# Gated four-lag rotary attention layer with sign-weight feed-forward and residual

A Trainium2 kernel in Tile, and a series of changes to it. Each change is traced through the code, then its result is given.

The kernel normalises 2048 tokens, a block at a time, into the transposed buffer `xnT` and walks four blocks of 512 tokens and, inside each, eight pairs of heads. `step(p, b)` forms the queries, keys and lagged products of block `b + 1` while it forms the values, gates and output projection of block `b`. The tensor engine multiplies into a six-bank pool `mm` and two summing banks, the vector and scalar engines combine the results, and accumulating DMAs add partial sums in SBUF and DRAM. Tile orders accesses from the traced program and passes a slot on when its tile is released, and the `InOrder` wrappers `pe` and `dve` keep the instructions issued through them in program order. The pool `pre` runs the first block's feed-forward beside the first queries and keys, and `ffw` and `ff` hold the remaining feed-forward blocks.

## The inputs

The reference program's inputs, by name, type and shape:

~~~text
L0_attn_x: float32 [1, 2048, 512]
L0_attn_Wq: float32 [512, 2048]
L0_attn_Wk: float32 [512, 2048]
L0_attn_Wv: float32 [512, 2048]
L0_attn_Wz: float32 [512, 2048]
L0_attn_Wa: float32 [512, 16]
L0_attn_Wb: float32 [512, 16]
L0_attn_conv_q_w: float32 [2048, 4]
L0_attn_conv_k_w: float32 [2048, 4]
L0_attn_conv_v_w: float32 [2048, 4]
L0_attn_norm_w: float32 [2048]
L0_attn_Wout: float32 [2048, 512]
L0_ffn_up_weight: float32 [2048, 512]
L0_ffn_down_weight: float32 [512, 2048]
L0_ffn_up_scale: float32 [2048]
L0_ffn_down_scale: float32 [512]
L0_ffn_output_scale: float32 [1]
~~~

## The kernel

This version passes the check below.

~~~python
from contextlib import ExitStack
import numpy as np
import concourse.bass as bass
import concourse.tile as tile
from concourse import mybir
from concourse._compat import with_exitstack
from concourse.masks import make_identity
F32 = mybir.dt.float32
F32R = mybir.dt.float32r
AF = mybir.ActivationFunctionType
ALU = mybir.AluOpType
PSUM = bass.MemoryType.PSUM
P = 128
S = 2048
HID = 512
H = 16
D = 128
LAGS = 4
HALO = LAGS - 1
CH = H * D
KC = HID // P
NP = H // 2
TB = 512
NTB = S // TB
TC = TB // P
NT = S // P
LW = P // LAGS
FF = 2048
NFC = FF // P
ROPE_BASE = 1000000.0
EPS_LN = 1e-5
EPS_RMS = 1e-6
NORM_MIN = 1e-12
class InOrder:
    def __init__(self, tc, engine):
        self.tc, self.engine = tc, engine
    def __getattr__(self, op):
        def run(*args, **kwargs):
            return self.tc.keep_in_program_order(getattr(self.engine, op)(*args, **kwargs))
        return run
@with_exitstack
def recurrent_layer(ctx: ExitStack, tc: tile.TileContext, a: dict, out: bass.AP):
    nc = tc.nc
    pe, dve = InOrder(tc, nc.tensor), InOrder(tc, nc.vector)
    pool = InOrder(tc, nc.gpsimd)
    act = InOrder(tc, nc.scalar)
    loads = {"by": nc.sync}
    const = ctx.enter_context(tc.tile_pool(name="const", bufs=1))
    xnT = const.tile([P, KC, HALO + S], F32, name="xnT")
    ss_acc = const.tile([P, NT], F32, name="ss_acc")
    ident = const.tile([P, P], F32, name="ident")
    of_head = const.tile([P, NP, LW], F32, name="of_head")
    turns = const.tile([P, 4], F32, name="turns")
    w_ab = const.tile([P, KC, LW], F32, name="w_ab")
    no_ab = const.tile([LW, HALO], F32, name="no_ab")
    of_heads = const.tile([P, NP // 2, LW], F32, name="of_heads")
    ones = const.tile([P, LW], F32, name="ones")
    eps_ln = const.tile([P, 1], F32, name="eps_ln")
    eps_rms = const.tile([P, 1], F32, name="eps_rms")
    conv_w = const.tile([P, 3, NP, 2, LAGS], F32, name="conv_w")
    norm_w = const.tile([P, NP, 2], F32, name="norm_w")
    up_scale = const.tile([P, NFC], F32, name="up_scale")
    kept = {n: const.tile([P, NP, 2, HALO], F32, name=f"kept_{n}") for n in ("rq", "rk", "rv", "k", "v")}
    kept_r = const.tile([LW, HALO], F32, name="kept_r")
    dram = ctx.enter_context(tc.tile_pool(name="dram", bufs=1, space=bass.MemoryType.DRAM))
    s_dram = dram.tile([S, HID], F32, name="s_dram")
    ln_dram = [dram.tile([2, TB], F32, name=f"ln_dram{b}") for b in range(NTB)]
    ab_dram = dram.tile([LW, HALO + S], F32, name="ab_dram")
    ss_dram = dram.tile([NTB, TB], F32, name="ss_dram")
    signs_dram = {n: dram.tile([P, NFC, HID], F32R, name=f"{n}_signs") for n in ("up", "down")}
    f_dram = dram.tile([TB, HID], F32, name="f_dram")
    co_dram = [dram.tile([LAGS, LW, TB], F32, name=f"co_dram{b}") for b in range(NTB)]
    att = ctx.enter_context(ExitStack())
    mm = att.enter_context(tc.tile_pool(name="mm", bufs=6, space=PSUM))
    sums = att.enter_context(tc.tile_pool(name="sums", bufs=1, space=PSUM))
    qk = att.enter_context(ExitStack())
    qks = qk.enter_context(tc.tile_pool(name="qks", bufs=1))
    make_identity(nc, ident)
    nc.vector.memset(ones, 1.0)
    nc.vector.memset(eps_ln, EPS_LN)
    nc.vector.memset(eps_rms, EPS_RMS)
    nc.vector.memset(xnT[:, :, 0:HALO], 0.0)
    for n in kept:
        nc.gpsimd.memset(kept[n], 0.0)
    nc.gpsimd.memset(kept_r, 0.0)
    nc.gpsimd.memset(no_ab, 0.0)
    def small_loads():
        nc.sync.dma_start(conv_w, a["conv_w"])
        nc.sync.dma_start(w_ab, a["w_ab"])
        nc.sync.dma_start(ab_dram[:, 0:HALO], no_ab)
        nc.sync.dma_start(turns, a["turns"])
        nc.sync.dma_start(of_head, a["of_head"])
        nc.sync.dma_start(of_heads, a["of_heads"])
        nc.sync.dma_start(norm_w, a["norm_w"])
        nc.sync.dma_start(up_scale, a["up_scale"])
    gates = {}
    def first_layer_norm():
        mv = qks.tile([P, TC, 2], F32, tag="mv", name="mv0", bufs=2)
        rstd = qks.tile([P, TC], F32, tag="rstd", name="rstd0", bufs=2)
        x_in = qks.tile([P, TC, HID], F32, tag="pr", name="x_in0", bufs=2)
        def measure(c):
            st = qks.tile([P, 6], F32, tag="st", name=f"st{c}", bufs=2)
            dve.bn_stats(st, x_in[:, c, :])
            dve.bn_aggr(mv[:, c, :], st)
            one = slice(c, c + 1)
            act.activation(rstd[:, one], mv[:, one, 1], AF.Sqrt, bias=eps_ln)
        def normalise(c):
            one = slice(c, c + 1)
            dve.reciprocal(rstd[:, one], rstd[:, one])
            dve.tensor_scalar(
                x_in[:, c, :], x_in[:, c, :], mv[:, c, 0:1], rstd[:, one], ALU.subtract, ALU.mult
            )
        def transpose(c):
            tp = mm.tile([P, KC, P], F32, tag="mm", name=f"tp{c}")
            for k in range(KC):
                pe.transpose(tp[:, k, :], x_in[:, c, k * P : (k + 1) * P], ident)
            act.copy(xnT[:, :, HALO + c * P : HALO + (c + 1) * P], tp)
        for c in range(TC):
            nc.sync.dma_start(x_in[:, c, :], a["x"][c * P : (c + 1) * P, :])
        for half in range(2):
            for c in range(2 * half, 2 * half + 2):
                measure(c)
            for c in range(2 * half, 2 * half + 2):
                normalise(c)
        transpose(0)
        idle_work(TB // 2)
        transpose(1)
        idle_work(TB // 2)
        return lambda: (transpose(2), transpose(3))
    means = {}
    means = {}
    def statistics(b, c):
        if c == 0:
            means[b] = qks.tile([P, TC, 2], F32, tag="mv", name=f"mv{b}", bufs=2)
            nc.sync.dma_start(xnT[:, :, HALO + b * TB : HALO + (b + 1) * TB], a["xT"][b])
        t = b * TC + c
        x_in = qks.tile([P, HID], F32, tag="x_in", name=f"x_in{t}", bufs=1)
        nc.sync.dma_start(x_in, a["x"][t * P : (t + 1) * P, :])
        st = qks.tile([P, 6], F32, tag="st", name=f"st{t}", bufs=2)
        dve.bn_stats(st, x_in)
        dve.bn_aggr(means[b][:, c, :], st)
    def centre(b):
        mv = means.pop(b)
        ln = qks.tile([P, 2, TC], F32, tag="ln", name=f"ln{b}", bufs=2)
        nc.scalar.mul(ln[:, 0, :], mv[:, :, 0], -1.0)
        nc.scalar.activation(ln[:, 1, :], mv[:, :, 1], AF.Sqrt, bias=eps_ln)
        dve.reciprocal(ln[:, 1, :], ln[:, 1, :])
        for i in range(2):
            nc.sync.dma_start(ln_dram[b][i].rearrange("(c p) -> p c", p=P), ln[:, i, :])
        less = ln_dram[b][0:1].partition_broadcast(P)
        for k in range(KC):
            nc.gpsimd.dma_start(
                xnT[:, k : k + 1, HALO + b * TB : HALO + (b + 1) * TB], less, accum_op=ALU.add
            )
    def divide(b):
        rstd = qks.tile([P, TB], F32, tag="rq", name=f"rstd{b}", bufs=1)
        nc.sync.dma_start(rstd, ln_dram[b][1].partition_broadcast(P))
        at = xnT[:, :, HALO + b * TB : HALO + (b + 1) * TB]
        dve.tensor_tensor(at, at, rstd.unsqueeze(1).to_broadcast([P, KC, TB]), ALU.mult)
    def gate_products(b):
        chunks = mm.tile([P, TB], F32, tag="mm", name=f"ab{b}")
        for k in range(KC):
            pe.matmul(
                chunks[LW * k : LW * k + LW, :],
                w_ab[:, k, :],
                xnT[:, k, HALO + b * TB : HALO + (b + 1) * TB],
                start=True,
                stop=True,
                tile_position=(0, LW * k),
            )
        ab = qks.tile([P, TB], F32, tag="rk", name=f"ab_sb{b}", bufs=1)
        nc.scalar.copy(ab, chunks)
        to = ab_dram[:, HALO + b * TB : HALO + (b + 1) * TB]
        nc.gpsimd.dma_start(to, ab[0:LW, :])
        for k in range(1, KC):
            nc.gpsimd.dma_start(to, ab[LW * k : LW * k + LW, :], accum_op=ALU.add)
    def gate(b):
        g = qks.tile([P, TB], F32, tag="gate", name=f"gate{b}", bufs=1)
        other = qks.tile([P, TB], F32, tag="rk", name=f"gate_b{b}", bufs=1)
        for r in range(0, P, H):
            lo = HALO + b * TB - r // LW
            nc.sync.dma_start(g[r : r + H, :], ab_dram[0:H, lo : lo + TB])
            nc.sync.dma_start(other[r : r + H, :], ab_dram[H:, HALO + b * TB : HALO + (b + 1) * TB])
        dve.tensor_tensor(g, g, other, ALU.mult)
        nc.scalar.activation(g, g, AF.Sigmoid)
        gates[b] = g
    weights = {}
    def load(pool, n, p, b):
        w = pool.tile([P, KC, 2 * P], F32, tag="w", name=f"w{n}{p}_{b}", bufs=3)
        loads["by"].dma_start(w, a[f"w{n}"][p])
        weights[n] = w
    def with_halo(pool, name, tag, bufs, p, b):
        t = pool.tile([P, 2, HALO + TB], F32, tag=tag, name=f"{name}_{p}_{b}", bufs=bufs)
        nc.scalar.copy(t[:, :, 0:HALO], kept[name][:, p])
        return t
    def keep_halo(name, t, p, b):
        if b < NTB - 1:
            nc.scalar.copy(kept[name][:, p], t[:, :, TB : TB + HALO])
    def first_product(to, second_half):
        pps = [mm.tile([P, TB], F32, tag="mm", name=f"pq{j}_0_0") for j in range(2)]
        for lo in range(0, TB, TB // 2):
            for j in range(2):
                for k in range(KC):
                    pe.matmul(
                        pps[j][:, lo : lo + TB // 2],
                        weights["q"][:, k, j * P : (j + 1) * P],
                        xnT[:, k, HALO + lo : HALO + lo + TB // 2],
                        start=(k == 0),
                        stop=(k == KC - 1),
                    )
                if lo == j == 0:
                    second_half()
        for j in range(2):
            nc.scalar.activation(to[:, j, :], pps[j], AF.Silu)
    def project(n, p, b, to):
        if n == "q" and p == b == 0:
            first_product(to, second_half)
            return
        for j in range(2):
            pp = mm.tile([P, TB], F32, tag="mm", name=f"p{n}{j}_{p}_{b}")
            for k in range(KC):
                pe.matmul(
                    pp,
                    weights[n][:, k, j * P : (j + 1) * P],
                    xnT[:, k, HALO + b * TB : HALO + (b + 1) * TB],
                    start=(k == 0),
                    stop=(k == KC - 1),
                )
            nc.scalar.activation(to[:, j, :], pp, AF.Silu)
    def raw_of(pool, n, p, b, bufs=2):
        raw = with_halo(pool, f"r{n}", "raw", bufs, p, b)
        project(n, p, b, raw[:, :, HALO:])
        keep_halo(f"r{n}", raw, p, b)
        return raw
    def convolve(i, p, raw, to):
        for j in range(2):
            nc.scalar.mul(to[:, j, :], raw[:, j, HALO:], conv_w[:, i, p, j, LAGS - 1 : LAGS])
            for w in range(LAGS - 2, -1, -1):
                dve.scalar_tensor_tensor(
                    to[:, j, :],
                    raw[:, j, w : w + TB],
                    conv_w[:, i, p, j, w : w + 1],
                    to[:, j, :],
                    ALU.mult,
                    ALU.add,
                )
    banks = {}
    dots_due = []
    squares_due = []
    outputs_due = []
    def queries(p, b):
        if p or b:
            load(qks, "q", p, b)
        q = qks.tile([P, LAGS, 2, TB], F32, tag="q", name=f"q_{p}_{b}", bufs=1)
        q0 = q[:, LAGS - 1]
        convolve(0, p, raw_of(qks, "q", p, b), q0)
        return q
    def turn(q):
        q0, q1 = q[:, LAGS - 1], q[:, LAGS - 2]
        nc.scalar.mul(q1, q0, turns[:, 0:1])
        for j in range(2):
            dve.scalar_tensor_tensor(
                q1[:, j, :], q0[:, 1 - j, :], turns[:, 2 - j : 3 - j], q1[:, j, :], ALU.mult, ALU.add
            )
        for s in range(2, LAGS):
            at = LAGS - 1 - s
            dve.scalar_tensor_tensor(
                q[:, at], q[:, at + 1], turns[:, 3:4], q[:, at + 2], ALU.mult, ALU.subtract
            )
    def products(p, b, q, between=None, beside_k=None):
        n = f"_{p}_{b}"
        load(qks, "k", p, b)
        q0 = q[:, LAGS - 1]
        k = with_halo(qks, "k", "k", 1, p, b)
        raw = raw_of(qks, "k", p, b)
        if p % 2 == 0:
            sum_squares()
        convolve(1, p, raw, k[:, :, HALO:])
        keep_halo("k", k, p, b)
        if between:
            between()
        turn(q)
        if beside_k:
            beside_k()
        sq = [qks.tile([P, 2, TB], F32, tag=f"sq{j}", name=f"sq{j}" + n, bufs=2 - j) for j in range(2)]
        for j in range(2):
            nc.scalar.activation(sq[j][:, 0], q0[:, j], AF.Square)
            nc.scalar.activation(sq[j][:, 1], k[:, j, HALO:], AF.Square)
        nc.gpsimd.dma_start(sq[0], sq[1], accum_op=ALU.add)
        squares_due.append((p, sq[0]))
        def product(to, j, lo, hi):
            k0 = k[:, j, lo : lo + TB]
            k_lags = bass.AP(k0.tensor, k0.offset, [k0.ap[0], [1, hi - lo], k0.ap[1]])
            dve.tensor_tensor(to, q[:, lo:hi, j, :], k_lags, ALU.mult)
        pr = qks.tile([P, LAGS, TB], F32, tag="pr", name="pr0" + n, bufs=2)
        product(pr, 0, 0, LAGS)
        if not b or p % 2 == 0:
            pr1 = qks.tile([P, LAGS, TB], F32, tag="pr", name="pr1" + n, bufs=2)
            product(pr1, 1, 0, LAGS)
            if b:
                nc.gpsimd.dma_start(pr, pr1, accum_op=ALU.add)
            elif p < NP - 1:
                dve.tensor_tensor(pr, pr, pr1, ALU.add)
        else:
            product(q[:, :, 1], 1, 0, LAGS)
            if p == 1:
                nc.gpsimd.dma_start(pr, q[:, :, 1], accum_op=ALU.add)
            else:
                dve.tensor_tensor(pr, pr, q[:, :, 1], ALU.add)
        if not b:
            prs = [pr, pr1] if p == NP - 1 else [pr]
            dots_due.append([p, prs, of_head[:, p], p == NP - 1, True])
            return
        for h in range(0, P, D // 2):
            first, second = slice(h, h + D // 4), slice(h + D // 4, h + D // 2)
            if p % 2 == 0:
                nc.gpsimd.dma_start(pr[first], pr[second], accum_op=ALU.add)
            else:
                both = dots_due[-1][1][0]
                nc.gpsimd.dma_start(both[second], pr[first])
                nc.gpsimd.dma_start(both[second], pr[second], accum_op=ALU.add)
        if p % 2 == 0:
            dots_due.append([p, [pr], of_heads[:, p // 2], p == NP - 2, False])
        else:
            dots_due[-1][-1] = True
    def add(to, s, heads, src, start, stop):
        rows = to[LW * s : LW * s + LW, :]
        pe.matmul(rows, heads, src, start=start, stop=stop, tile_position=(0, LW * s))
    def sum_squares():
        if not squares_due:
            return
        if squares_due[0][0] == 0:
            banks["squares"] = sums.tile([P, TB], F32, tag="squares", name="squares")
        for p, sq in squares_due:
            for i in (1, 0):
                add(banks["squares"], 2 * (p % 2) + 1 - i, of_head[:, p], sq[:, i, :], p < 2, p >= NP - 2)
        squares_due.clear()
    def sum_dots():
        p, prs, heads, last, _ = dots_due.pop(0)
        if p == 0:
            banks["dots"] = sums.tile([P, TB], F32, tag="dots", name="dots")
        for pr in prs:
            for s in range(LAGS):
                src = pr[:, LAGS - 1 - s, :]
                add(banks["dots"], s, heads, src, p == 0, last and pr is prs[-1])
    def sums_of_o(b):
        so = mm.tile([P, TB], F32, tag="mm", name=f"so{b}")
        for j in range(2):
            add(so, j, ones, squares[b][:, j], True, True)
        row = vs.tile([P, HID], F32, tag="part", name=f"so_sb{b}", bufs=3)
        nc.scalar.copy(row[0 : 2 * LW], so[0 : 2 * LW])
        nc.gpsimd.dma_start(ss_dram[b : b + 1], row[0:1])
        nc.gpsimd.dma_start(ss_dram[b : b + 1], row[LW : LW + 1], accum_op=ALU.add)
    squares = {}
    rows = {}
    def norms(b):
        sqs = banks["squares"]
        r = qks.tile([P, HALO + TB], F32, tag="r", name=f"r{b}", bufs=1)[0 : 2 * LW]
        nc.scalar.copy(r[0:LW, 0:HALO], kept_r)
        sq2 = qks.tile([P, TB], F32, tag="rk", name=f"sq2{b}", bufs=1)[0 : 2 * LW]
        nc.scalar.copy(sq2, sqs[2 * LW :, :])
        norm = r[:, HALO:]
        dve.tensor_tensor(norm, sq2, sqs[0 : 2 * LW, :], ALU.add)
        dve.tensor_scalar_max(norm, norm, NORM_MIN * NORM_MIN)
        nc.scalar.activation(norm, norm, AF.Sqrt)
        rows[b] = r
    def norms_in_rows(b):
        r = rows[b]
        dve.reciprocal(r[:, HALO:], r[:, HALO:])
        if b < NTB - 1:
            nc.scalar.copy(kept_r, r[0:LW, TB : TB + HALO])
        rk = qks.tile([P, TB], F32, tag="rk", name=f"rk{b}", bufs=1)
        rq = qks.tile([P, TB], F32, tag="rq", name=f"rq{b}", bufs=1)
        for s in range(LAGS):
            at = slice(LW * s, LW * s + LW)
            nc.sync.dma_start(rq[at, :], r[LW :, HALO:])
            nc.sync.dma_start(rk[at, :], r[0:LW, HALO - s : HALO - s + TB])
        rows[b] = rk, rq
    def coefficients(b):
        dots = banks["dots"]
        rk, rq = rows.pop(b)
        dve.tensor_tensor(rq, rq, gates.pop(b), ALU.mult)
        dve.scalar_tensor_tensor(rk, dots, 1.0 / D**0.5, rk, ALU.mult, ALU.mult)
        dve.tensor_tensor(rk, rk, rq, ALU.mult)
        nc.sync.dma_start(co_dram[b].rearrange("s r t -> (s r) t"), rk)
    gated = {}
    def values(p, b, raw):
        v = with_halo(vs, "v", "v", 1, p, b)
        convolve(2, p, raw, v[:, :, HALO:])
        keep_halo("v", v, p, b)
        return v
    def load_wo(p, b):
        wo = vs.tile([P, 2, HID], F32, tag="wo", name=f"wo_{p}_{b}", bufs=3)
        loads["by"].dma_start(wo, a["wo"][p])
        return wo
    def gates_of_output(p, b):
        z = vs.tile([P, 2, TB], F32, tag="z", name=f"z_{p}_{b}", bufs=1)
        project("z", p, b, z)
        return z
    def weighted(p, b, v):
        n = f"_{p}_{b}"
        o = vs.tile([P, 2, TB], F32, tag="o", name="o" + n, bufs=1)
        for s in range(LAGS):
            if s % 2 == 0:
                bc = vs.tile([P, 2, TB], F32, tag="bc", name=f"bc{s}" + n, bufs=3)
                for h in range(2):
                    row = co_dram[b][s : s + 2, 2 * p + h, :]
                    loads["by"].dma_start(
                        bc[h * D // 2 : (h + 1) * D // 2], row.partition_broadcast(D // 2)
                    )
            b2 = bc[:, s % 2].unsqueeze(1).to_broadcast([P, 2, TB])
            v_s = v[:, :, HALO - s : HALO - s + TB]
            if s == 0:
                dve.tensor_tensor(o, v_s, b2, ALU.mult)
            else:
                te = vs.tile([P, 2, TB], F32, tag="te", name=f"te{s}" + n, bufs=2)
                dve.tensor_tensor(te, v_s, b2, ALU.mult)
                dve.tensor_tensor(o, o, te, ALU.add)
        if p == 0:
            squares[b] = vs.tile([P, 2, TB], F32, tag="ss", name=f"ss{b}", bufs=1)
            nc.scalar.activation(squares[b], o, AF.Square)
        else:
            o2 = vs.tile([P, 2, TB], F32, tag="o2", name="o2" + n, bufs=1)
            nc.scalar.activation(o2, o, AF.Square)
            pool.dma_start(squares[b], o2, accum_op=ALU.add)
        return o
    def gated_output(p, b, o, z, wo):
        oz = vs.tile([P, 2, TB], F32, tag="oz", name=f"oz_{p}_{b}", bufs=3)
        for j in range(2):
            dve.scalar_tensor_tensor(
                oz[:, j, :], o[:, j, :], norm_w[:, p, j : j + 1], z[:, j, :], ALU.mult, ALU.mult
            )
        gated[p] = oz, wo
        if p % 2 == 1:
            pairs = gated.pop(p - 1), gated.pop(p)
            outputs_due.append(lambda midway: output_projection(p, b, midway, *pairs))
        if p == NP - 1:
            outputs_due.append(lambda midway: sums_of_o(b))
    def output_projection(p, b, midway, *pairs):
        for c in range(TC):
            if midway and c == TC // 2:
                midway()
            po = mm.tile([P, HID], F32, tag="mm", name=f"po{c}_{p}_{b}")
            for i, (of, w) in enumerate(pairs):
                for j in range(2):
                    pe.matmul(
                        po,
                        of[:, j, c * P : (c + 1) * P],
                        w[:, j, :],
                        start=(i == 0 and j == 0),
                        stop=(i == 1 and j == 1),
                    )
            part = vs.tile([P, HID], F32, tag="part", name=f"part{c}_{p}_{b}", bufs=3)
            nc.scalar.copy(part, po)
            t = b * TC + c
            rows = s_dram[t * P : (t + 1) * P, :]
            if p == 1:
                nc.gpsimd.dma_start(rows, part)
            else:
                nc.gpsimd.dma_start(rows, part, accum_op=ALU.add)
    def output_projections(midway=None):
        if midway and not outputs_due:
            midway()
        while outputs_due:
            outputs_due.pop(0)(midway)
            midway = None
    first_due = []
    def step(p, b, beside_q=None, beside_k=None):
        at = b >= 0
        change = p == 0 and at
        q = queries(p, b + 1)
        if beside_q:
            beside_q()
        if change and b:
            sum_squares()
            norms(b)
        due = bool(dots_due) and dots_due[0][-1]
        if change and not b:
            def beside_k():
                norms(b)
                norms_in_rows(b)
        products(p, b + 1, q, (lambda: norms_in_rows(b)) if change and b else None, beside_k)
        if p == NP - 1 and b + 2 < NTB:
            gate_products(b + 2)
        if at:
            load(vs, "v", p, b)
            raw = raw_of(vs, "v", p, b, 1)
        if first_due:
            first_due.pop()()
        if at:
            v = values(p, b, raw)
        midway = sum_dots if due else None
        late = at and p == 2
        if not late:
            output_projections(midway)
        if change:
            coefficients(b)
        if at:
            load(vs, "z", p, b)
            wo = load_wo(p, b)
            z = gates_of_output(p, b)
            if late:
                output_projections(midway)
            out_of = lambda: gated_output(p, b, weighted(p, b, v), z, wo)
            if change:
                first_due.append(out_of)
            else:
                out_of()
        if p == 1 and at:
            gate(b + 1)
        if b + 2 < NTB:
            if p < TC:
                statistics(b + 2, p)
            if p == TC - 1:
                centre(b + 2)
            elif p == 5:
                divide(b + 2)
    still = qks.tile([P, 2, HALO + TB], F32, tag="raw", name="still", bufs=2)
    nc.vector.memset(still[:, 0, :], 0.0)
    unread = mm.tile([P, TB], F32, tag="mm", name="unread")
    def idle_work(n):
        pe.matmul(unread[:, 0:n], still[:, 0, 0:P], still[:, 0, 0:n], start=True, stop=True)
    for n in (TB, TB, TB // 2):
        idle_work(n)
    other_chunks = first_layer_norm()
    load(qks, "q", 0, 0)
    small_loads()
    def in_two_terms(pool, x, tag, bufs, shape, name):
        hi = pool.tile(shape, F32R, tag=f"{tag}_hi", name=f"{name}_hi", bufs=bufs)
        lo = pool.tile(shape, F32R, tag=f"{tag}_lo", name=f"{name}_lo", bufs=bufs)
        dve.tensor_copy(hi, x)
        dve.tensor_tensor(lo, x, hi, ALU.subtract)
        return hi, lo
    def tokens(b):
        return xnT[:, :, HALO + b * TB : HALO + (b + 1) * TB]
    def up_projection(ph, pool, f, b, up_f, xs):
        for k in range(KC):
            for i, term in enumerate(xs):
                pe.matmul(
                    ph,
                    up_f[:, k, :],
                    term[:, k, :],
                    start=(k == 0 and i == 0),
                    stop=(k == KC - 1 and i == 1),
                )
        hid = pool.tile([P, TB], F32, tag="hid", name=f"hid{f}_{b}", bufs=3)
        nc.scalar.activation(hid, ph, AF.Relu, scale=up_scale[:, f : f + 1])
        return in_two_terms(pool, hid, "hid", 5, [P, TB], f"hid{f}_{b}")
    G = 4
    with tc.tile_pool(name="pre", bufs=1, side="right") as pre:
        signs = {}
        def fetch(g, which):
            for f in range(G * g, G * g + G):
                raw = pre.tile([P, HID], F32, tag="raw", name=f"pre_{which}_raw{f}", bufs=4)
                src = a[which][f]
                nc.sync.dma_start(raw, src.rearrange("p k m -> p (k m)") if which == "up" else src)
                sign = pre.tile([P, HID], F32R, tag="sign", name=f"pre_{which}{f}", bufs=8)
                nc.scalar.activation(sign, raw, AF.Sign)
                nc.gpsimd.dma_start(signs_dram[which][:, f], sign)
                signs[which, f] = sign
        hids = {}
        def ups(lo, hi):
            for f in range(lo, hi):
                up_f = signs.pop(("up", f)).rearrange("p (k m) -> p k m", k=KC)
                ph = mm.tile([P, TB], F32, tag="mm", name=f"ph{f}")
                hids[f] = up_projection(ph, pre, f, 0, up_f, xs)
        def downs(g, lo, hi):
            for c in range(lo, hi):
                pf = mm.tile([P, HID], F32, tag="mm", name=f"pf{g}_{c}")
                for f in range(G * g, G * g + G):
                    for i, term in enumerate(hids[f]):
                        pe.matmul(
                            pf,
                            term[:, c * P : (c + 1) * P],
                            signs["down", f],
                            start=(f == G * g and i == 0),
                            stop=(f == G * g + G - 1 and i == 1),
                        )
                part = pre.tile([P, HID], F32, tag="part", name=f"f{g}_{c}", bufs=3)
                nc.scalar.copy(part, pf)
                to = f_dram[c * P : (c + 1) * P, :]
                if g == 0:
                    nc.gpsimd.dma_start(to, part)
                else:
                    nc.gpsimd.dma_start(to, part, accum_op=ALU.add)
        xs = None
        def second_half():
            nonlocal xs
            other_chunks()
            xs = in_two_terms(pre, tokens(0), "xs", 1, [P, KC, TB], "xs0")
        for p in range(NP):
            g = p // 2
            if p == 0:
                def first_ups():
                    fetch(0, "up")
                    ups(0, G)
                step(p, -1, None, first_ups)
            elif p % 2 == 0:
                step(p, -1, lambda: ups(G * g, G * g + 2), lambda: ups(G * g + 2, G * g + G))
            else:
                step(p, -1, lambda: downs(g, 0, 2), lambda: downs(g, 2, TC))
            if p < NP - 1:
                fetch((p + 1) // 2, "down" if p % 2 == 0 else "up")
            if p == 0:
                gate_products(0)
            elif p == 2:
                gate(0)
    vs = att.enter_context(tc.tile_pool(name="vs", bufs=1, side="right"))
    for b in range(NTB - 1):
        for p in range(NP):
            step(p, b)
    last = NTB - 1
    loads["by"] = InOrder(tc, nc.sync)
    load(vs, "v", 0, last)
    raw = raw_of(vs, "v", 0, last, 1)
    load(vs, "v", 1, last)
    load(vs, "z", 0, last)
    sum_squares()
    norms(last)
    norms_in_rows(last)
    v = values(0, last, raw)
    raw = raw_of(vs, "v", 1, last, 1)
    load(vs, "v", 2, last)
    wo = load_wo(0, last)
    z_weights = {0: weights["z"]}
    load(vs, "z", 1, last)
    z_weights[1] = weights["z"]
    sum_dots()
    coefficients(last)
    output_projections()
    qk.close()
    ffw = ctx.enter_context(tc.tile_pool(name="ffw", bufs=1))
    up = ffw.tile([P, NFC, HID], F32R, name="up")
    NFD = 4
    first_down = ffw.tile([P, NFD, HID], F32R, name="first_down")
    down_scale = ffw.tile([P, HID], F32, name="down_scale")
    out_scale = ffw.tile([P, 1], F32, name="out_scale")
    rms = ffw.tile([P, NT], F32, name="rms")
    def ups_ahead(f, ph):
        hids.append((1, f, up_projection(ph, ffw, f, 1, up_of(f), xs)))
    def up_of(f):
        return up[:, f].rearrange("p (k m) -> p k m", k=KC)
    v_weights = {}
    for p in range(NP + 1):
        if 1 < p < NP:
            weights["v"] = v_weights.pop(p)
            raw = raw_of(vs, "v", p, last, 1)
        if p:
            weights["z"] = z_weights.pop(p - 1)
            z = gates_of_output(p - 1, last)
        if p % 2 == 1:
            output_projections()
        if 1 < p < NP:
            load(vs, "z", p, last)
            z_weights[p] = weights["z"]
        if 0 < p < NP:
            v = values(p, last, raw)
        if p and p + 2 < NP:
            load(vs, "v", p + 2, last)
        if p + 2 < NP:
            v_weights[p + 2] = weights["v"]
        if p:
            gated_output(p - 1, last, o, z, wo)
        if p < NP:
            o = weighted(p, last, v)
        if 0 < p < NP:
            wo = load_wo(p, last)
        if p < NP:
            some = slice(2 * p, 2 * p + 2)
            pool.dma_start(up[:, some], signs_dram["up"][:, some])
        else:
            pool.dma_start(first_down, signs_dram["down"][:, 0:NFD])
        if p == 4:
            xs = in_two_terms(ffw, tokens(1), "xs", 1, [P, KC, TB], "xs1")
    hids = []
    for f in range(2):
        ups_ahead(f, mm.tile([P, TB], F32, tag="mm", name=f"ph{f}_1"))
    output_projections()
    nc.sync.dma_start(down_scale, a["down_scale"].partition_broadcast(P))
    nc.sync.dma_start(out_scale, a["out_scale"].partition_broadcast(P))
    nc.sync.dma_start(ss_acc, ss_dram.rearrange("b (c p) -> p (b c)", p=P))
    nc.scalar.activation(rms, ss_acc, AF.Sqrt, bias=eps_rms, scale=1.0 / CH)
    dve.reciprocal(rms, rms)
    att.close()
    with tc.tile_pool(name="ff", bufs=1, side="right") as ff, tc.tile_pool(
        name="ph", bufs=3, space=PSUM
    ) as phs, tc.tile_pool(name="pf", bufs=1, space=PSUM) as pfs:
        down = ff.tile([P, NFC - NFD, HID], F32R, name="down")
        for f in range(NFD, NFC, G):
            nc.gpsimd.dma_start(down[:, f - NFD : f - NFD + G], signs_dram["down"][:, f : f + G])
        def ends(b, banks=None):
            loaded = []
            for c in range(TC):
                t = b * TC + c
                rows = slice(t * P, (t + 1) * P)
                x = ff.tile([P, HID], F32, tag="x", name=f"x{t}", bufs=4)
                nc.sync.dma_start(x, a["x"][rows, :])
                y = ff.tile([P, HID], F32, tag="y", name=f"y{t}", bufs=4)
                nc.sync.dma_start(y, s_dram[rows, :])
                g = ff.tile([P, HID], F32, tag="g", name=f"g{t}", bufs=4)
                if not banks:
                    nc.sync.dma_start(g, f_dram[rows, :])
                loaded.append((rows, x, y, g))
            def scale(c):
                g = loaded[c][-1]
                dve.scalar_tensor_tensor(
                    g, banks[c] if banks else g, out_scale, down_scale, ALU.mult, ALU.mult
                )
            def silu(c):
                g = loaded[c][-1]
                nc.scalar.activation(g, g, AF.Silu)
            def by_y(c):
                _, _, y, g = loaded[c]
                t = b * TC + c
                dve.scalar_tensor_tensor(g, y, rms[:, t : t + 1], g, ALU.mult, ALU.mult)
            def plus_x(c):
                rows, x, _, g = loaded[c]
                dve.tensor_tensor(g, g, x, ALU.add)
                nc.sync.dma_start(out[rows, :], g)
            def gate(c):
                silu(c)
                by_y(c)
                plus_x(c)
            if b == last:
                return scale, silu, by_y, plus_x
            return scale, gate
        def down_projection(c, f, terms):
            for i, term in enumerate(terms):
                pe.matmul(
                    pf[c],
                    term[:, c * P : (c + 1) * P],
                    first_down[:, f] if f < NFD else down[:, f - NFD],
                    start=(f == 0 and i == 0),
                    stop=(f == NFC - 1 and i == 1),
                )
        for b in range(1, NTB):
            pf = [pfs.tile([P, HID], F32, name=f"pf{c}") for c in range(TC)]
            for f in range(2, NFC + 2):
                ub, uf = (b, f) if f < NFC else (b + 1, f - NFC)
                if uf == 0 and ub < NTB:
                    xs = ahead
                if ub < NTB:
                    ph = phs.tile([P, TB], F32, name="ph")
                    hids.append((ub, uf, up_projection(ph, ffw, uf, ub, up_of(uf), xs)))
                if b == 1 and f == 2:
                    scale, gate = ends(0)
                if b == 1 and f in (6, 8, 10, 12):
                    scale(f // 2 - 3)
                    gate(f // 2 - 3)
                if b > 1 and f < 2 + TC:
                    gate(f - 2)
                if f == NFC - 4 and b + 1 < NTB:
                    ahead = in_two_terms(
                        ff if b == 1 else ffw, tokens(b + 1), "xs", 1, [P, KC, TB], f"xs{b + 1}"
                    )
                if b == last and f >= NFC - 3:
                    continue
                _, df, terms = hids.pop(0)
                for c in range(TC):
                    down_projection(c, df, terms)
            if b == last:
                scale, silu, by_y, plus_x = ends(b, pf)
                n = len(hids)
                def downs(c, lo, hi):
                    for _, df, terms in hids[lo:hi]:
                        down_projection(c, df, terms)
                    if hi == n:
                        scale(c)
                        silu(c)
                downs(0, 0, n - 1)
                downs(1, 0, 2)
                downs(0, n - 1, n)
                downs(1, 2, n)
                by_y(0)
                plus_x(0)
                by_y(1)
                downs(2, 0, n)
                plus_x(1)
                by_y(2)
                downs(3, 0, n)
                plus_x(2)
                by_y(3)
                plus_x(3)
            else:
                scale, gate = ends(b, pf)
                for c in range(TC):
                    scale(c)
def _by_pairs(w):
    w = w.reshape(*w.shape[:-1], NP, 2, 2, D // 2)
    return np.swapaxes(w, -2, -3).reshape(*w.shape[:-4], NP, 2, P)
def _laid_out(i):
    a = {"x": i["L0_attn_x"].reshape(S, HID)}
    a["xT"] = a["x"].reshape(NTB, TB, KC, P).transpose(0, 3, 2, 1)
    for n in "qkvz":
        w = _by_pairs(i[f"L0_attn_W{n}"].reshape(KC, P, CH))
        a[f"w{n}"] = w.transpose(2, 1, 0, 3, 4).reshape(NP, P, KC, 2 * P)
    a["wo"] = _by_pairs(i["L0_attn_Wout"].T).transpose(1, 3, 2, 0)
    w_ab = np.concatenate([i[f"L0_attn_W{n}"] for n in "ab"], axis=1)
    a["w_ab"] = w_ab.reshape(KC, P, LW).transpose(1, 0, 2)
    conv = [_by_pairs(i[f"L0_attn_conv_{n}_w"].T) for n in "qkv"]
    a["conv_w"] = np.stack(conv).transpose(4, 0, 2, 3, 1)
    a["norm_w"] = _by_pairs(i["L0_attn_norm_w"]).transpose(2, 0, 1)
    a["up"] = i["L0_ffn_up_weight"].reshape(NFC, P, KC, P).transpose(0, 3, 2, 1)
    a["down"] = i["L0_ffn_down_weight"].T.reshape(NFC, P, HID)
    a["up_scale"] = i["L0_ffn_up_scale"].reshape(NFC, P).T
    a["down_scale"] = i["L0_ffn_down_scale"]
    a["out_scale"] = i["L0_ffn_output_scale"]
    return a
def _constants():
    f = np.float32
    inv = f(1.0) / f(ROPE_BASE) ** (np.arange(0, D, 2, dtype=f) / f(D))
    turn = np.tile(inv.astype(np.float64), 2)
    turns = np.stack([np.cos(turn), np.sin(turn), -np.sin(turn), 2 * np.cos(turn)], axis=1)
    row = np.arange(LW) % H
    half = np.arange(P) // 64
    of_head = (row[None, None, :] == 2 * np.arange(NP)[None, :, None] + half[:, None, None])
    second = np.arange(P) % 64 // 32
    head = 4 * np.arange(NP // 2)[None, :] + (2 * second + half)[:, None]
    of_heads = row[None, None, :] == head[:, :, None]
    return {
        "of_heads": of_heads.astype(f),
        "turns": turns.astype(f),
        "of_head": of_head.astype(f),
    }
def kernel(**inputs):
    import concourse.bacc as bacc
    from concourse.bass_utils import run_bass_kernel_spmd
    inputs = {n: np.asarray(v) for n, v in inputs.items()}
    laid = {**_laid_out(inputs), **_constants()}
    nc = bacc.Bacc("TRN2", target_bir_lowering=False, num_devices=1)
    arrays, args = {}, {}
    for n, v in laid.items():
        v = np.ascontiguousarray(v)
        arrays[f"in_{n}_dram"] = v
        args[n] = nc.dram_tensor(
            f"in_{n}_dram", v.shape, mybir.dt.from_np(v.dtype), kind="ExternalInput"
        ).ap()
    out = nc.dram_tensor("out_0_dram", (S, HID), F32, kind="ExternalOutput").ap()
    with tile.TileContext(nc) as tc:
        recurrent_layer(tc, args, out)
    r = run_bass_kernel_spmd(nc, [arrays], core_ids=[0])
    return r.results[0]["out_0_dram"].reshape(1, S, HID)
~~~

## The check

Each version is built for the chip and then run in the instruction-level simulator with its race detector on. The run must end, and the outputs must be finite and agree with the reference within bounds. A version can fail by a data race (a PSUM bank conflict among them), a semaphore race, a deadlock, NaN or inf, wrong values, a read of memory that it has not written, or a refusal by the build. The simulator fills memory that was never written with NaN and refuses most reads of bytes that still belong to an earlier tile. Tile gives a tile its slot at its first write; tiles of one tag take their slots in the order in which the code first writes them, while other ready work may be reordered; a deadlock over slots is found when the kernel is built.

## Change 1, to the kernel above

This one passes the check and is taken as given; a later change starts from it.

~~~diff
--- before.py
+++ after.py
@@ -126,7 +126,10 @@
         idle_work(TB // 2)
         transpose(1)
         idle_work(TB // 2)
-        return lambda: (transpose(2), transpose(3))
+        def second_half():
+            transpose(2)
+            transpose(3)
+        return second_half
     means = {}
     means = {}
     def statistics(b, c):
~~~

## Change 2, to the kernel above

~~~diff
--- before.py
+++ after.py
@@ -522,7 +522,7 @@
         pe.matmul(unread[:, 0:n], still[:, 0, 0:P], still[:, 0, 0:n], start=True, stop=True)
     for n in (TB, TB, TB // 2):
         idle_work(n)
-    other_chunks = first_layer_norm()
+    second_half = first_layer_norm()
     load(qks, "q", 0, 0)
     small_loads()
     def in_two_terms(pool, x, tag, bufs, shape, name):
@@ -583,11 +583,7 @@
                     nc.gpsimd.dma_start(to, part)
                 else:
                     nc.gpsimd.dma_start(to, part, accum_op=ALU.add)
-        xs = None
-        def second_half():
-            nonlocal xs
-            other_chunks()
-            xs = in_two_terms(pre, tokens(0), "xs", 1, [P, KC, TB], "xs0")
+        xs = in_two_terms(pre, tokens(0), "xs", 1, [P, KC, TB], "xs0")
         for p in range(NP):
             g = p // 2
             if p == 0:
~~~

The change binds the function returned by `first_layer_norm` directly to `second_half` and splits `tokens(0)` into `xs` once, ahead of the loop over `p`. Two things are to be checked: whether every column of `xnT` that `tokens(0)` covers is written before `in_two_terms` reads it, and whether `first_product` still runs the remaining transposes before its matmuls on the upper half of the columns.

`tokens(0)` is `xnT[:, :, HALO : HALO + TB]`, columns 3 to 514. The memset covers only `0:HALO`, and `statistics` loads blocks from `b + 2`, which starts at 1. The only writers of these columns are the copies in `transpose(c)`, 128 columns each. `first_layer_norm` calls `transpose(0)` and `transpose(1)`, so columns 3 to 258 are written; `transpose(2)` and `transpose(3)` sit in the returned lambda.

The new `xs = in_two_terms(...)` stands before the loop, and the lambda is first called inside `step(0, -1)`. `dve.tensor_copy(hi, x)` is therefore traced while columns 259 to 514 have no writer. The later copies are ordered after this read, so no wait can supply the data.

At the second place, `project` finds the outer `second_half`, and `first_product` calls it at `if lo == j == 0:`. The upper matmuls, with `lo` at 256, are traced after both remaining copies, so that place holds. `xs` is already split by then: half of its source was read before anything wrote it.

Verdict: it reads memory that it has not written, or goes out of bounds.

Result: the version read memory that it had not written, or went out of bounds.

~~~text
RuntimeError: Attempt to read data for sbuf tensor xnT_58 (id: 6) accessed memory that's partially uninitialized
~~~

## Change 3, on top of change 1

~~~diff
--- before.py
+++ after.py
@@ -397,7 +397,7 @@
         loads["by"].dma_start(wo, a["wo"][p])
         return wo
     def gates_of_output(p, b):
-        z = vs.tile([P, 2, TB], F32, tag="z", name=f"z_{p}_{b}", bufs=1)
+        z = vs.tile([P, 2, TB], F32, tag="z", name=f"z_{p}_{b}", bufs=2)
         project("z", p, b, z)
         return z
     def weighted(p, b, v):
@@ -525,7 +525,7 @@
         pe.matmul(unread[:, 0:n], still[:, 0, 0:P], still[:, 0, 0:n], start=True, stop=True)
     for n in (TB, TB, TB // 2):
         idle_work(n)
-    other_chunks = first_layer_norm()
+    second_half = first_layer_norm()
     load(qks, "q", 0, 0)
     small_loads()
     def in_two_terms(pool, x, tag, bufs, shape, name):
@@ -586,11 +586,7 @@
                     nc.gpsimd.dma_start(to, part)
                 else:
                     nc.gpsimd.dma_start(to, part, accum_op=ALU.add)
-        xs = None
-        def second_half():
-            nonlocal xs
-            other_chunks()
-            xs = in_two_terms(pre, tokens(0), "xs", 1, [P, KC, TB], "xs0")
+        xs = in_two_terms(pre, tokens(0), "xs", 1, [P, KC, TB], "xs0")
         for p in range(NP):
             g = p // 2
             if p == 0:
@@ -649,14 +645,11 @@
             weights["v"] = v_weights.pop(p)
             raw = raw_of(vs, "v", p, last, 1)
         if p:
-            weights["z"] = z_weights.pop(p - 1)
             z = gates_of_output(p - 1, last)
         if p % 2 == 1:
             output_projections()
-        if 1 < p < NP:
+        if 0 < p < NP:
             load(vs, "z", p, last)
-            z_weights[p] = weights["z"]
-        if 0 < p < NP:
             v = values(p, last, raw)
         if p and p + 2 < NP:
             load(vs, "v", p + 2, last)
~~~

The change gives `z` two buffers, builds `xs` ahead of the loop over `p` with `second_half` bound to `first_layer_norm`'s result, and drops the `z_weights` bookkeeping from the last block's loop. Two things are to be checked: whether `weights["z"]` holds pair `p - 1`'s weights at each `gates_of_output(p - 1, last)`, and whether `xnT` is written throughout `tokens(0)` before `in_two_terms` reads it.

Before the last loop, `load(vs, "z", 1, last)` is the final binding of `weights["z"]`. At `p == 1` nothing rebinds it, so `gates_of_output(0, last)` would use pair 1's weights; later trips find pair `p - 1`. That is a fault in values. `tokens(0)` covers columns 3 to 514, and when `in_two_terms` is traced only `transpose(0)` and `transpose(1)` have written, up to column 258. That is a second fault. Both need a run, and the build comes first.

The build must place `ffw` after `qk.close()`, while `const` and `vs` are still open. In `vs`, `w`, `wo`, `bc` and `oz` take 48 KiB, `part` 6, `te` 8, `o`, `ss` and `o2` 12, `raw` and `v` just over 8, and `z` with two buffers 8: about 90 KiB. `const` takes 36.7 KiB. `ffw` needs 32 for `up`, 8 for `first_down`, 2 for `down_scale`, 26 for the `hid` tags and 16 for `xs`, so 84 and a little.

The sum is above 210 KiB, and the Trainium skill's page "SBUF — State Buffer" leaves about 208 usable. The pool `ffw` cannot be placed.

Verdict: the build refuses it.

Result: the version was refused by the build.

~~~text
ValueError: Not enough space for pool "ffw" with 84.09375 kb per partition, max_allocated=0 in MemoryType.SB. There was 81.0625 kb per partition left
  Pool allocated at kernel.py:631
  line 836, in kernel: recurrent_layer(tc, args, out)
~~~

## Change 4, to the kernel above

~~~diff
--- before.py
+++ after.py
@@ -85,7 +85,6 @@
     nc.gpsimd.memset(kept_r, 0.0)
     nc.gpsimd.memset(no_ab, 0.0)
     def small_loads():
-        nc.sync.dma_start(conv_w, a["conv_w"])
         nc.sync.dma_start(w_ab, a["w_ab"])
         nc.sync.dma_start(ab_dram[:, 0:HALO], no_ab)
         nc.sync.dma_start(turns, a["turns"])
@@ -211,7 +210,7 @@
                 if lo == j == 0:
                     second_half()
         for j in range(2):
-            nc.scalar.activation(to[:, j, :], pps[j], AF.Silu)
+            act.activation(to[:, j, :], pps[j], AF.Silu)
     def project(n, p, b, to):
         if n == "q" and p == b == 0:
             first_product(to, second_half)
@@ -269,7 +268,8 @@
             )
     def products(p, b, q, between=None, beside_k=None):
         n = f"_{p}_{b}"
-        load(qks, "k", p, b)
+        if p or b:
+            load(qks, "k", p, b)
         q0 = q[:, LAGS - 1]
         k = with_halo(qks, "k", "k", 1, p, b)
         raw = raw_of(qks, "k", p, b)
@@ -524,6 +524,8 @@
         idle_work(n)
     other_chunks = first_layer_norm()
     load(qks, "q", 0, 0)
+    nc.sync.dma_start(conv_w, a["conv_w"])
+    load(qks, "k", 0, 0)
     small_loads()
     def in_two_terms(pool, x, tag, bufs, shape, name):
         hi = pool.tile(shape, F32R, tag=f"{tag}_hi", name=f"{name}_hi", bufs=bufs)
@@ -555,7 +557,7 @@
                 src = a[which][f]
                 nc.sync.dma_start(raw, src.rearrange("p k m -> p (k m)") if which == "up" else src)
                 sign = pre.tile([P, HID], F32R, tag="sign", name=f"pre_{which}{f}", bufs=8)
-                nc.scalar.activation(sign, raw, AF.Sign)
+                (act if f < G else nc.scalar).activation(sign, raw, AF.Sign)
                 nc.gpsimd.dma_start(signs_dram[which][:, f], sign)
                 signs[which, f] = sign
         hids = {}
@@ -591,10 +593,7 @@
         for p in range(NP):
             g = p // 2
             if p == 0:
-                def first_ups():
-                    fetch(0, "up")
-                    ups(0, G)
-                step(p, -1, None, first_ups)
+                step(p, -1, lambda: fetch(0, "up"), lambda: ups(0, G))
             elif p % 2 == 0:
                 step(p, -1, lambda: ups(G * g, G * g + 2), lambda: ups(G * g + 2, G * g + G))
             else:
~~~

The change takes the load of `conv_w` out of `small_loads`, loads the first `k` weights earlier, moves `fetch(0, "up")` beside the queries, and issues the first Silus and Signs through `act`. Two things are to be checked: whether the `act` order can always advance given the slots of `raw` and `sign`, and whether `weights["k"]` still names a live tile of tag `w` when `project` reads it.

Through `act` the traced order is four `Sqrt`, four `xnT` copies, two `Silu`, four "up" `Sign` and, from `fetch(0, "down")`, four "down" `Sign`. The `Silu`s wait for `first_product`'s matmuls, which need the `q` weights and copies earlier in that order, and write the second `raw` tile of `qks`, after `still`, with two slots. The "up" raws fill the four `raw` slots of `pre`. A "down" raw waits for a slot whose only reader is an "up" `Sign`, earlier on `act`. Eight `sign` tiles meet eight slots. No entry waits for a later one, so the order advances.

Tag `w` has three slots; the early loads give `q` and `k` two of them. For `p == b == 0` both guarded loads are skipped, and the SBUF tiles that `fetch` uses are all of `pre`. `project` thus reads the early `k` tile in eight matmuls. Pair 1's `q` takes the third slot, and a slot is released only after all accessors of its tile, so the `k` tile is live throughout.

`conv_w` is still loaded before any `convolve`, and `fetch` and `xs` both precede `ups(0, G)`.

Verdict: it passes the check.

Result: the version passed the check.

## Change 5, on top of change 4

~~~diff
--- before.py
+++ after.py
@@ -248,8 +248,7 @@
     squares_due = []
     outputs_due = []
     def queries(p, b):
-        if p or b:
-            load(qks, "q", p, b)
+        load(qks, "q", p, b)
         q = qks.tile([P, LAGS, 2, TB], F32, tag="q", name=f"q_{p}_{b}", bufs=1)
         q0 = q[:, LAGS - 1]
         convolve(0, p, raw_of(qks, "q", p, b), q0)
@@ -268,8 +267,7 @@
             )
     def products(p, b, q, between=None, beside_k=None):
         n = f"_{p}_{b}"
-        if p or b:
-            load(qks, "k", p, b)
+        load(qks, "k", p, b)
         q0 = q[:, LAGS - 1]
         k = with_halo(qks, "k", "k", 1, p, b)
         raw = raw_of(qks, "k", p, b)
~~~

The change removes the `if p or b` conditions, so `queries` and `products` load their weights for the first pair too, after the early loads of the same weights. Two things are to be checked: whether the early tiles of tag `w` free their slots so that the repeated loads can be placed, and whether `project` reads the tiles last stored in `weights["q"]` and `weights["k"]`.

Tag `w` in `qks` has `bufs=3`, and its first writes now run: early `q`, early `k`, the load in `queries`, the load in `products`. The first three take the three slots at once. The fourth needs a released slot. The early `q` tile has one accessor, its own DMA, because `weights["q"]` is rebound before any matmul that reads it is traced; it is released when that DMA is done. Pair 1's `q` then takes the early `k` tile's slot, which has no reader either. Pair 1's `k` waits for the repeated `q` tile's 16 matmuls, traced earlier. No load waits for anything behind it.

`load` ends with `weights[n] = w`. `queries` calls it before `raw_of`, so `first_product` picks up the repeated tile, and all 16 matmuls depend on that tile's DMA. `products` likewise loads before its `raw_of`, and `project` reads the repeated `k` tile in eight matmuls. Both repeated loads copy the same sources, `a["wq"][0]` and `a["wk"][0]`, so the products are those of pair 0, and the `Silu`s on `act` wait only for earlier work.

Verdict: it passes the check.

Result: the version passed the check.

## Change 6, on top of change 4

~~~diff
--- before.py
+++ after.py
@@ -302,11 +302,10 @@
             elif p < NP - 1:
                 dve.tensor_tensor(pr, pr, pr1, ALU.add)
         else:
-            product(q[:, :, 1], 1, 0, LAGS)
-            if p == 1:
-                nc.gpsimd.dma_start(pr, q[:, :, 1], accum_op=ALU.add)
-            else:
-                dve.tensor_tensor(pr, pr, q[:, :, 1], ALU.add)
+            for lo in range(0, LAGS, 2):
+                half = qks.tile([P, 2, TB], F32, tag="half", name=f"half{lo}" + n, bufs=1)
+                product(half, 1, lo, lo + 2)
+                dve.tensor_tensor(pr[:, lo : lo + 2], pr[:, lo : lo + 2], half, ALU.add)
         if not b:
             prs = [pr, pr1] if p == NP - 1 else [pr]
             dots_due.append([p, prs, of_head[:, p], p == NP - 1, True])
@@ -489,18 +488,13 @@
             first_due.pop()()
         if at:
             v = values(p, b, raw)
-        midway = sum_dots if due else None
-        late = at and p == 2
-        if not late:
-            output_projections(midway)
+        output_projections(sum_dots if due else None)
         if change:
             coefficients(b)
         if at:
             load(vs, "z", p, b)
             wo = load_wo(p, b)
             z = gates_of_output(p, b)
-            if late:
-                output_projections(midway)
             out_of = lambda: gated_output(p, b, weighted(p, b, v), z, wo)
             if change:
                 first_due.append(out_of)
~~~

The change forms the odd pairs' second product in two rounds through a new tile, `half`, added on the vector engine, and runs `output_projections` at one place for every `p`. Two things are to be checked: whether `half`'s one slot fits in `qks` and passes to the second round only after the first add, and whether `output_projections` at `p == 2` gets its slots ahead of `gates_of_output`.

`half` is `[P, 2, TB]` in F32, 4 KiB per partition. With it `qks` holds about 82.4 KiB, beside 36.7 for `const` and 86.1 for `vs`: near 205 of the 208 KiB that are usable. On `dve`, kept in program order, each round is a product into `half` and an add into `pr`. The second tile can take the single slot only when the first is released, after its last accessor, the first add, which precedes the second product in that order. Rounds `lo` 0 and 2 cover rows 0 to 3 of `q` and `pr` once; the last key window ends just before column 515, the width of `k`. The DMAs out of `pr` depend on both adds.

At `p == 2`, `outputs_due` holds pair 1's projection. Its `wo` tiles come from steps 0 and 1 and its `oz` tiles both from step 1, two of three slots each. Its four `po` tiles now precede the two `pz` tiles in `mm`'s six slots, and each is released by its copy to `part`. `sum_dots` writes the `dots` bank that `coefficients` read in step 0. `z` waits only for pair 1's gating, traced before. Each of these waits points backward. Pair 2's `pr1`, whose slot frees when `sum_dots` has read pair 0's `pr`, waits for the same later matmuls as before, now without the `pz` products ahead of them on `pe`; the `v` and `po` products still ahead need no later vector work.

Verdict: it passes the check.

Result: the version passed the check.

## Change 7, to the kernel above

~~~diff
--- before.py
+++ after.py
@@ -394,7 +394,7 @@
         loads["by"].dma_start(wo, a["wo"][p])
         return wo
     def gates_of_output(p, b):
-        z = vs.tile([P, 2, TB], F32, tag="z", name=f"z_{p}_{b}", bufs=1)
+        z = vs.tile([P, 2, TB], F32, tag="z", name=f"z_{p}_{b}", bufs=2)
         project("z", p, b, z)
         return z
     def weighted(p, b, v):
@@ -522,7 +522,7 @@
         pe.matmul(unread[:, 0:n], still[:, 0, 0:P], still[:, 0, 0:n], start=True, stop=True)
     for n in (TB, TB, TB // 2):
         idle_work(n)
-    other_chunks = first_layer_norm()
+    second_half = first_layer_norm()
     load(qks, "q", 0, 0)
     small_loads()
     def in_two_terms(pool, x, tag, bufs, shape, name):
@@ -583,11 +583,7 @@
                     nc.gpsimd.dma_start(to, part)
                 else:
                     nc.gpsimd.dma_start(to, part, accum_op=ALU.add)
-        xs = None
-        def second_half():
-            nonlocal xs
-            other_chunks()
-            xs = in_two_terms(pre, tokens(0), "xs", 1, [P, KC, TB], "xs0")
+        xs = in_two_terms(pre, tokens(0), "xs", 1, [P, KC, TB], "xs0")
         for p in range(NP):
             g = p // 2
             if p == 0:
~~~

The change gives `z` two buffers, binds `first_layer_norm`'s result to `second_half`, and calls `in_two_terms` on `tokens(0)` once before the loop over `p`. Two things are to be checked: whether the second `z` buffer leaves `vs` room in SBUF beside `qks` and later `ffw`, and whether the transposes have written all of `tokens(0)` in `xnT` before `in_two_terms` reads it.

`z` is `[P, 2, TB]` in F32, 4 KiB a buffer. With two of them `vs` holds `w`, `wo`, `bc` and `oz` at 12 KiB each, `part` 6, `te` 8, `o`, `ss` and `o2` 12, `raw` and `v` just over 8, and `z` 8: about 90 KiB. `const` is 36.7 KiB and `qks` 78.4, so those three make some 205 KiB and fit the 208 that the Trainium skill's page "SBUF — State Buffer" leaves usable.

`qk.close()` then frees `qks`, but `att`, which holds `vs`, closes only after `ffw` has been opened. `ffw` needs 32 KiB for `up`, 8 for `first_down`, 2 for `down_scale`, 26 for the `hid` tags and 16 for `xs`, a little over 84. With `const` and `vs` that is above 210 KiB, so the build cannot place `ffw`.

At the second place, `transpose(0)` and `transpose(1)` have written columns 3 to 258 of `xnT`, while `tokens(0)` reaches column 514; the other two transposes wait inside `first_product`. `in_two_terms` would read unwritten columns, but only a run meets that fault, and the build stops before one.

Verdict: the build refuses it.

Result: the version was refused by the build.

~~~text
ValueError: Not enough space for pool "ffw" with 84.09375 kb per partition, max_allocated=0 in MemoryType.SB. There was 81.0625 kb per partition left
  Pool allocated at kernel.py:628
  line 836, in kernel: recurrent_layer(tc, args, out)
~~~
